# A change to a kernel

A Trainium2 kernel in raw Bass. Each change is traced through the code before it is run; then its result is given, and at the end why.

## The inputs

From the reference program:

~~~python
kernel_name = 'mk_conv_preact_d2_conv_nchw64_r2_781dd5'
~~~

The reference program's inputs, by name, type and shape:

~~~text
x: float32 [8, 32, 128, 128]
L0_conv_w_x_r: float32 [32, 32, 16]
L0_conv_w_x_i: float32 [32, 32, 16]
L0_conv_w_y_r: float32 [32, 32, 16]
L0_conv_w_y_i: float32 [32, 32, 16]
L0_conv_mix_w: float32 [32, 32]
L0_conv_mix_b: float32 [32]
L1_conv_w_om: float32 [27, 32, 3, 3]
L1_conv_b_om: float32 [27]
L1_conv_weight: float32 [32, 32, 3, 3]
L1_conv_bias: float32 [32]
~~~

## The kernel

This version passes the check below. Parts that the changes do not touch are left out, as marked.

~~~python
import itertools
import concourse.bass as bass
from concourse import mybir
from contextlib import ExitStack
fp32 = mybir.dt.float32
fp16 = mybir.dt.float16
i32 = mybir.dt.int32
u32 = mybir.dt.uint32
ALU = mybir.AluOpType
ACT = mybir.ActivationFunctionType
AX = mybir.AxisListType
C = 32
H = W = 128
IPG = 4
P = IPG * C
HW = H * W
MODES = 16
KS = 3
TAPS = KS * KS
REACH = 2
NSH = 2 * REACH + 1
REG_R, REG_C = 8, 16
TILE_R, TILE_C = 2, 8
TOP, LEFT = 3, 4
PADR = TOP + H + TOP
PADC = LEFT + W + LEFT
NT = W // TILE_C
NPAIR = H // TILE_R
PX = TILE_R * W
OMC = 3 * TAPS
OMG = IPG * C
SQ = NSH * NSH
BLK = 32
QUADS = P // BLK
ROUNDS = KS * TILE_R
RB = IPG * KS
RPX = RB * BLK
RW = QUADS * RPX
SLOT = IPG * NT
YXM = 3 * ROUNDS // TILE_R * RB
VGROUPS = [(0, 1, 2), (3, 4, 5), (6, 7, 8), (9, 10, 11), (12, 13), (14, 15)]
TAPC = TAPS * TILE_R * TILE_C
OM_AT, OMT_AT, CONV_AT = 0, 1, 4
T_AT = (1, 2, 3, 5)
HATS_AT = 2
V_ACT = (1, 1, 1, 0, 1, 1)
UNROLL = 2
NV2 = IPG * KS
BN_EPS = 1e-5
XCH = 512
NXC = HW // XCH
RPC = XCH // W
LOADS = 8
XHR = 8
def v_count(act, gi):
    return sum(1 for a in V_ACT[:gi] if a == act)
VN = [v_count(0, len(VGROUPS)), v_count(1, len(VGROUPS))]
def build(nc, g_count, x, wxr, wxi, wyr, wyi, mixt, mixb, womt, bom, wct, biasc,
          dft, inv, ident_d, perm, sel, cols, gtab, out):
    ctx = ExitStack()
    with ctx:
        def sb(name, shape, dt=fp32):
            return ctx.enter_context(nc.sbuf_tensor(name, shape, dt))
        def pb(name, shape, dt=fp32):
            return ctx.enter_context(nc.psum_tensor(name, shape, dt))
        def sem(name):
            return ctx.enter_context(nc.semaphore(name))
        x1_d = nc.dram_tensor("x1_scratch", (g_count * P, HW), fp32, kind="Internal").ap()
        xh_d = nc.dram_tensor("xh_scratch", (g_count * P, PADR * PADC), fp32, kind="Internal").ap()
        xt_d = nc.dram_tensor("xt_scratch", (g_count * IPG * HW, C), fp32, kind="Internal").ap()
        AW = ROUNDS * RW
        VW = NT * TAPC
        UW = TILE_R * 2 * TAPS * IPG * NSH
        OMW = IPG * TILE_R * PADC
# ... lines 75 to 77 left out
        X = [big[:, g * HW:(g + 1) * HW] for g in range(g_count)]
        A, VS, XT = areas[0:2], areas[2:4], areas[4:6]
        PT = areas[6].rearrange("p (s n) -> p s n", s=2)
        PH = areas[6].bitcast(fp16).rearrange("p (s n h) -> p s n h", s=2, h=2)
        U = areas[7].rearrange("p (i m k) -> p i m k", i=TILE_R, k=NSH)
        HT = areas[8].rearrange("p (s i m k) -> p s i m k", s=2, i=TILE_R, k=NSH)
        wino = areas[9].rearrange("p (s b r x) -> p s b r x", s=2, b=IPG, r=TILE_R)
        ident = sb("ident", [P, P])
        dft_s = sb("dft_s", [H, 2 * MODES])
        inv_s = sb("inv_s", [2 * MODES, H])
        wsp = sb("wsp", [C, 4, C * MODES])
        mwb = sb("mwb", [P, P])
        mixb_s = sb("mixb_s", [P, 1])
        wom = sb("wom", [KS * C, KS, C])
        bom_s = sb("bom_s", [OMG, 1])
        wc = sb("wc", [KS * C, KS, C])
        v2 = sb("v2", [KS * C, IPG, KS, PX])
        bias_s = sb("bias_s", [P, 1])
        perm_s = sb("perm_s", [P, P])
        sel_s = sb("sel_s", [P, (TILE_R + KS - 1) * (KS + 1), P], fp16)
        cols_s = sb("cols_s", [P, 4 + NSH])
        stats = sb("stats", [P, NXC, 6])
        mv = sb("mv", [P, 2, 2])
# ... lines 101 to 107 left out
        xx = sb("xx", [P, 2, 2, H])
        wm = sb("wm", [P, 2, P])
        strips = sb("strips", [P, PADC // TILE_C, REG_R, TILE_C])
        zero = sb("zero", [P, TOP * PADC])
        win = sb("win", [P, 2, REG_R, PADC])
        stg = win
        x1r = sb("x1r", [P, 2, PX])
        outs = sb("outs", [P, 2, PX])
        om_s = sb("om_s", [P, PX])
        msk = sb("msk", [P, TILE_R, TAPS * IPG])
        reach = sb("reach", [P, TILE_R, 2 * TAPS * IPG])
        prod = sb("prod", [P, 2, RB, SQ])
        halves = sb("halves", [P, 2, RPX])
        half = halves[:, :, :].rearrange("p s n -> p (s n)").bitcast(fp16) \
# ... lines 122 to 125 left out
        at = [0]
        def take(rows, n, dt=fp32):
            t = big[0:rows, at[0]:at[0] + n]
            at[0] += n
            return t if dt == fp32 else t.bitcast(dt)
# ... lines 131 to 151 left out
        g_val = take(P, 4 * TAPS * C)
        g_tmp = take(P, TAPS * C)
        g_acc = take(P, TAPS * C)
        g_vT = take(KS * C, KS * W)
        g_out = take(C, W)
        pE = pb("pE", [P, QUADS * 512])
        pD = [pE[:, i * 512:(i + 1) * 512] for i in range(2)]
        pH = [pE[:, i * 512:(i + 1) * 512] for i in range(2, 4)]
        pV = [pb(f"pV{i}", [P, 512]) for i in range(2)]
        pM = pb("pM", [P, 512])
        pR = pb("pR", [P, 512])
        ident_ld = sem("ident_ld")
        const_ld = sem("const_ld")
        zeroed = sem("zeroed")
        blocks_ld = sem("blocks_ld")
# ... lines 167 to 187 left out
        norm1 = sem("norm1")
        xh_done = sem("xh_done")
        xh_st = [sem(f"xh_st{i}") for i in range(2)]
        pad_st = sem("pad_st")
        win_ld = [sem(f"win_ld{i}") for i in range(2)]
        wino_ld = [sem(f"wino_ld{i}") for i in range(2)]
        v2_ld = sem("v2_ld")
        x1_ld = [sem(f"x1_ld{i}") for i in range(2)]
        out_st = [sem(f"out_st{i}") for i in range(2)]
        om_done = sem("om_done")
        om_act = sem("om_act")
        omT_done = sem("omT_done")
        sub_done = sem("sub_done")
        reach_done = sem("reach_done")
        msk_done = sem("msk_done")
# ... lines 203 to 210 left out
        e_act = sem("e_act")
        e_dve = sem("e_dve")
        strips_done = sem("strips_done")
        t_done = sem("t_done")
        xt_done = sem("xt_done")
        v_done = sem("v_done")
        v_act = sem("v_act")
        v_dve = sem("v_dve")
        conv_done = sem("conv_done")
        out_ready = sem("out_ready")
        reach_col = sem("reach_col")
        reach_row = sem("reach_row")
        flag_set = sem("flag_set")
        g_const = sem("g_const")
        g_row_ld = sem("g_row_ld")
        g_row_T = sem("g_row_T")
# ... lines 227 to 229 left out
        images = g_count * IPG
        kinds = ("load", "om", "act", "idx", "valT", "copy", "conv", "out", "store", "own")
        g_sem = [{k: sem(f"g_{k}{g}") for k in kinds} for g in range(g_count)]
        g_gather = [[sem(f"g_gather{i}_{m}") for m in range(4)] for i in range(images)]
        OWN = 31
        NCONST = 9
        NBLOCK = 4 * IPG + 2 * KS
        N_XH = H // XHR
        PAIRS = g_count * NPAIR
        LOADROWS = H // LOADS
        LOADCH = NXC // LOADS
        def wait(eng, s, v):
            if not (isinstance(v, int) and v <= 0):
                eng.wait_ge(s, v)
        def steps(eng, step):
            def peeled(first, end):
                for N in range(first, end):
                    step(N, N % 2, [0 <= N - k < PAIRS for k in range(4)], lambda n: divmod(n, NPAIR))
            peeled(0, 4)
            for g in range(g_count):
                first, loops = g * NPAIR + 4, (NPAIR - 5) // UNROLL
                with eng.Fori(0, loops) as j:
                    for q in range(UNROLL):
                        step(j * UNROLL + (first + q), q % 2, [True] * 4,
                             lambda n, g=g: (g, n - g * NPAIR))
                peeled(first + loops * UNROLL, (g + 1) * NPAIR + (4 if g + 1 < g_count else 3))
        def evacuate(q, gi):
            tiles = VGROUPS[gi]
            n = len(tiles)
            dst = VS[q].rearrange("p (k t n) -> p t k n", k=KS, t=NT)[:, tiles[0]:tiles[0] + n]
            return dst, pV[gi % 2][:, 0:n * TAPC].rearrange("p (t k n) -> p t k n", t=n, k=KS)
        def expanded(q, r, h):
            src = pE[:, h * 1024:(h + 1) * 1024].rearrange("p (a n) -> p a n", a=2)[:, :, 0:RPX]
            return A[q][:, r * RW + h * (RW // 2):r * RW + (h + 1) * (RW // 2)] \
                .rearrange("p (a n j) -> p a n j", a=2, j=2), src.rearrange("p a (j n) -> p a n j", j=2)
        def rounds(on, N, q, r, ahead):
            if r + ahead < ROUNDS:
                return (N - 1, 1 - q, r + ahead) if on[1] else None
            return (N, q, r + ahead - ROUNDS) if on[0] else None
        block = ctx.enter_context(nc.Block())
        @block.sync
        def _(sp):
            def load_images(g):
                xg = x[g * IPG:(g + 1) * IPG].rearrange("b c h w -> (b c) (h w)")
                for i in range(LOADS):
                    lo, hi = i * LOADROWS * W, (i + 1) * LOADROWS * W
                    sp.dma_start(X[g][:, lo:hi], xg[:, lo:hi]).then_inc(x_ld[g][i], 16)
            sp.dma_start(ident[:, :], ident_d).then_inc(ident_ld, 16)
            load_images(0)
            for dst, src in ((dft_s[:, :], dft), (inv_s[:, :], inv),
# ... lines 280 to 284 left out
                             (perm_s[:, :], perm), (sel_s[:, :, :], sel)):
                sp.dma_start(dst, src).then_inc(const_ld, 16)
            for g in range(1, g_count):
                load_images(g)
            sp.wait_ge(zeroed, 1)
            for b in range(IPG):
                r, m = slice(b * C, (b + 1) * C), slice(b * C, b * C + OMC)
                sp.dma_start(mwb[r, r], mixt).then_inc(blocks_ld, 16)
                sp.dma_start(mixb_s[r, :], mixb).then_inc(blocks_ld, 16)
                sp.dma_start(bom_s[m, :], bom).then_inc(blocks_ld, 16)
                sp.dma_start(bias_s[r, :], biasc).then_inc(blocks_ld, 16)
            for ky in range(KS):
                r, k = slice(ky * C, (ky + 1) * C), slice(ky * KS, (ky + 1) * KS)
                sp.dma_start(wom[r, :, 0:OMC], womt[k].rearrange("k c m -> c k m")).then_inc(blocks_ld, 16)
                sp.dma_start(wc[r, :, :], wct[k].rearrange("k c o -> c k o")).then_inc(blocks_ld, 16)
            for g in range(g_count):
                for edge in (0, TOP + H):
                    sp.dma_start(xh_d[g * P:(g + 1) * P, edge * PADC:(edge + TOP) * PADC],
                                 zero[:, :]).then_inc(pad_st, 16)
            for g in range(g_count):
                for i in range(LOADS):
                    lo, hi = i * LOADROWS * W, (i + 1) * LOADROWS * W
                    sp.wait_ge(x1_done, g * NXC + (i + 1) * LOADCH)
                    sp.dma_start(x1_d[g * P:(g + 1) * P, lo:hi], X[g][:, lo:hi]).then_inc(x1_st, 16)
                with sp.Fori(0, N_XH // 2) as j:
                    for q in range(2):
# ... lines 311 to 316 left out
            for q in range(2):
                sp.wait_ge(xh_st[q], 16 * (N_XH // 2) * g_count)
            def load_window(n, q, place):
                g, local = place(n)
                wait(sp, strips_done, n - 1)
                src = local * (TILE_R * PADC)
                sp.dma_start(win[:, q, :, :].rearrange("p a b -> p (a b)"),
                             xh_d[g * P:(g + 1) * P, bass.ds(src, REG_R * PADC)]).then_inc(win_ld[q], 16)
                wait(sp, om_done, n - 1)
                for ky in range(KS):
                    rows = xh_d[g * P:(g + 1) * P, bass.ds(src + (TOP - 1 + ky) * PADC, TILE_R * PADC)]
                    sp.dma_start(wino[ky * C:(ky + 1) * C, q, :, :, :].rearrange("c b r x -> c b (r x)"),
                                 rows.rearrange("(b c) n -> c b n", b=IPG)).then_inc(wino_ld[q], 16)
            def step(N, q, on, place):
                if isinstance(N, int) and N == 0:
                    load_window(0, 0, place)
                if not isinstance(N, int) or N + 1 < PAIRS:
                    load_window(N + 1, 1 - q, place)
                if on[3]:
                    g, local = place(N - 3)
                    sp.wait_ge(out_ready, N - 2)
                    sp.dma_start(out[g * P:(g + 1) * P, bass.ds(local * PX, PX)], outs[:, 1 - q, :]) \
                        .then_inc(out_st[1 - q], 16)
                if on[1]:
                    g, local = place(N - 1)
                    wait(sp, out_ready, N - 2)
                    sp.dma_start(x1r[:, 1 - q, :], x1_d[g * P:(g + 1) * P, bass.ds(local * PX, PX)]) \
                        .then_inc(x1_ld[1 - q], 16)
                if on[2]:
                    sp.wait_ge(v_act, (N - 1) * VN[1])
                    sp.wait_ge(v_dve, (N - 1) * VN[0])
                    wait(sp, conv_done, N - 2)
                    for b in range(IPG):
                        for ky in range(KS):
                            sp.dma_start(v2[ky * C:(ky + 1) * C, b, :, :].rearrange("c k n -> c (k n)"),
                                         VS[q][b * C:(b + 1) * C, ky * KS * PX:(ky + 1) * KS * PX]) \
                                .then_inc(v2_ld, 16)
            steps(sp, step)
            for q in range(2):
                sp.wait_ge(out_st[q], 16 * (NPAIR // 2) * g_count)
            sp.wait_ge(flag_set, 1)
            far = sp.value_load(flag_i[0:1, 0:1], min_val=0, max_val=1)
            with sp.If(far > 0):
                sp.dma_start(g_tab, gtab).then_inc(g_const, 16)
                sp.dma_start(g_bom, bom.rearrange("m o -> o m").to_broadcast([P, OMC])).then_inc(g_const, 16)
                sp.dma_start(g_wom, womt.rearrange("k c m -> c k m")).then_inc(g_const, 16)
                sp.dma_start(g_wc, wct.rearrange("(j k) c o -> (k c) j o", j=KS)).then_inc(g_const, 16)
                for g in range(g_count):
                    xt_v = xt_d[g * IPG * HW:(g + 1) * IPG * HW, :].rearrange("(i y x) c -> x y i c", i=IPG, y=H)
# ... lines 366 to 375 left out
                for i in range(images):
                    m = g_sem[i // IPG]
                    at0 = (i % IPG) * H
                    with sp.Fori(0, H) as y:
                        sp.dma_start(g_win.rearrange("p r x -> p (r x)"),
                                     xh_d[i * C:(i + 1) * C, bass.ds(y * PADC + (TOP - 1) * PADC, KS * PADC)]) \
                            .then_inc(m["load"], 16)
                        sp.dma_start(g_x1, x1_d[i * C:(i + 1) * C, bass.ds(y * W, W)]).then_inc(m["load"], 16)
                        sp.wait_ge(m["out"], y + (at0 + 1))
                        sp.nop(nofuse=True)
                        sp.dma_start(out[i * C:(i + 1) * C, bass.ds(y * W, W)], g_out).then_inc(m["store"], 16)
                        sp.wait_ge(m["store"], (y + (at0 + 1)) * 16)
                        sp.nop(nofuse=True)
# ... lines 389 to 394 left out
            def step(N, q, on, place):
                for r in range(ROUNDS):
                    ahead = rounds(on, N, q, r, 3)
                    if ahead:
                        n, qn, rn = ahead
                        i, ky = rn % TILE_R, rn // TILE_R
                        if rn == 0:
                            pool.wait_ge(hats_done, n + 1)
                        wait(pool, high_done, n * ROUNDS + rn - 1)
                        wait(pool, low_done, n * ROUNDS + rn - 1)
                        pool.nop(nofuse=True)
                        o = ky * RB
                        hy = HT[:, qn, i, o:o + RB, :].rearrange("p m (s o) -> p m s o", o=1)
                        hx = HT[:, qn, i, TAPS * IPG + o:TAPS * IPG + o + RB, :] \
                            .rearrange("p m (o s) -> p m o s", o=1)
                        nc.gpsimd.tensor_tensor(
                            prod[:, rn % 2, :, :].rearrange("p m (a b) -> p m a b", a=NSH),
                            hy.to_broadcast([P, RB, NSH, NSH]), hx.to_broadcast([P, RB, NSH, NSH]),
                            ALU.mult).then_inc(prod_done, 1)
                    ahead = rounds(on, N, q, r, 2)
                    if ahead:
                        n, qn, rn = ahead
                        pool.wait_ge(high_done, n * ROUNDS + rn + 1)
                        pool.nop(nofuse=True)
                        nc.gpsimd.tensor_tensor(half[:, rn % 2, :, 0:SQ, 1], prod[:, rn % 2, :, :],
                                                half[:, rn % 2, :, 0:SQ, 0], ALU.subtract).then_inc(low_done, 1)
                    if on[1] and r == 0:
                        n = N - 1
                        pool.wait_ge(win_ld[1 - q], (n - (1 - q)) * 8 + 16)
                        wait(pool, t_done, n * 4)
                        pool.nop(nofuse=True)
                        nc.gpsimd.tensor_copy(strips[:, :, :, :].rearrange("p s r x -> p r s x"),
                                              win[:, 1 - q, :, :].rearrange("p r (s x) -> p r s x", x=TILE_C))                             .then_inc(strips_done, 1)
                    if on[0] and r == HATS_AT:
                        pool.wait_ge(lin_done, N + 1)
                        pool.wait_ge(msk_done, N + 1)
                        pool.nop(nofuse=True)
                        hy = HT[:, q, :, 0:TAPS * IPG, :]
                        m = msk[:, :, :].rearrange("p i (m o) -> p i m o", o=1)
                        nc.gpsimd.tensor_tensor(hy, hy, m.to_broadcast([P, TILE_R, TAPS * IPG, NSH]),
                                                ALU.mult).then_inc(hats_done, 1)
# ... lines 436 to 454 left out
        def _(act):
            act.wait_ge(const_ld, 16 * NCONST)
            def deviation(g, n):
                act.wait_ge(aggr, n * g_count + g + 1)
                nc.scalar.activation(col1[:, g, 5 * n:5 * n + 1], mv[:, g, 1:2], ACT.Sqrt,
                                     bias=cols_s[:, 3:4]).then_inc(sd_done, 1)
            for g in range(g_count):
                deviation(g, 0)
            act.wait_ge(zeroed, 1)
            def normalize(g, j, q):
                nc.scalar.activation(
                    stg[:, q, :, LEFT:LEFT + W],
                    X[g][:, bass.ds(j * (2 * XHR * W) + q * XHR * W, XHR * W)]
                    .rearrange("p (a b) -> p a b", b=W),
                    ACT.Identity, bias=col1[:, g, 7:8], scale=col1[:, g, 6:7]).then_inc(xh_done, 1)
            for g in range(g_count):
                deviation(g, 1)
# ... lines 472 to 479 left out
                        act.wait_ge(xh_st[q], (j + g * (N_XH // 2)) * 16)
                        normalize(g, j, q)
            act.wait_ge(x1_st, 16 * LOADS * g_count)
            act.wait_ge(blocks_ld, 16 * NBLOCK)
            def step(N, q, on, place):
                for r in range(ROUNDS):
                    ahead = rounds(on, N, q, r, 2)
                    if ahead:
                        n, qn, rn = ahead
                        act.wait_ge(prod_done, n * ROUNDS + rn + 1)
                        wait(act, pt_done, n * ROUNDS + rn - 1)
                        nc.scalar.activation(half[:, rn % 2, :, 0:SQ, 0], prod[:, rn % 2, :, :],
                                             ACT.Copy).then_inc(high_done, 1)
                    if on[1]:
                        act.wait_ge(e_done, (N - 1) * ROUNDS + (r + 1))
                        if r == 0:
                            wait(act, v_done, (N - 2) * len(VGROUPS))
                        nc.scalar.activation(*expanded(1 - q, r, 0), ACT.Copy).then_inc(e_act, 1)
                    if on[0] and r == OM_AT:
                        act.wait_ge(om_done, N + 1)
                        wait(act, omT_done, N)
                        nc.scalar.activation(
                            om_s[:, :].rearrange("p (i j t) -> p i j t", i=TILE_R, t=NT),
                            pM[:, 0:PX].rearrange("p (i t j) -> p i j t", i=TILE_R, t=NT),
                            ACT.Identity, bias=bom_s[:, 0:1]).then_inc(om_act, 1)
                    if on[0] and r == OMT_AT + 1:
                        u = U.rearrange("p i m k -> p (i m k)")
                        act.wait_ge(sub_done, N + 1)
                        nc.scalar.activation(u, u, ACT.Abs).then_inc(abs_done, 1)
                        act.wait_ge(abs_done, N + 1)
                        wait(act, prod_done, (N - 1) * ROUNDS)
                        nc.scalar.activation(HT[:, q, :, :, :].rearrange("p i m k -> p (i m k)"), u, ACT.Relu,
                                             bias=cols_s[:, 1:2], scale=-1.0).then_inc(lin_done, 1)
                    if on[2] and V_ACT[r]:
                        act.wait_ge(v_done, (N - 2) * len(VGROUPS) + (r + 1))
                        if v_count(1, r) == 0:
                            wait(act, v2_ld, (N - 3) * (16 * NV2))
                        nc.scalar.activation(*evacuate(q, r), ACT.Copy).then_inc(v_act, 1)
                    if on[0] and r == OMT_AT:
                        act.wait_ge(omT_done, N + 1)
                        wait(act, hats_done, N)
                        nc.scalar.activation(
                            msk[:, :, :],
                            pM[:, 0:PX].rearrange("p (i m) -> p i m", i=TILE_R)[:, :, 2 * TAPS * IPG:3 * TAPS * IPG],
                            ACT.Sigmoid).then_inc(msk_done, 1)
                    if on[1] and r in T_AT:
                        k = T_AT.index(r)
                        act.wait_ge(t_done, (N - 1) * 4 + (k + 1))
                        if k == 0:
                            wait(act, v_done, (N - 3) * len(VGROUPS) + len(VGROUPS))
                        nc.scalar.activation(XT[1 - q][:, k * 512:(k + 1) * 512], pR[:, :],
                                             ACT.Copy).then_inc(xt_done, 1)
# ... lines 532 to 542 left out
        def _(dve):
            own = [0]
            def link(ins):
                own[0] += 1
                ins.then_inc(dve_own, 1)
                dve.wait_ge(dve_own, own[0])
# ... lines 549 to 608 left out
            for g in range(g_count):
                with dve.Fori(0, NXC // 2) as j:
                    for q in range(2):
# ... lines 612 to 621 left out
                        nc.vector.bn_stats(stats[:, bass.ds(k, 1), :].rearrange("p a b -> p (a b)"),
                                           X[g][:, bass.ds(j * (2 * XCH) + q * XCH, XCH)]).then_inc(x1_done, 1)
                dve.wait_ge(x1_done, (g + 1) * NXC)
                dve.wait_ge(sd_done, g_count)
# ... lines 626 to 633 left out
            def turn(n, rn):
                dve.wait_ge(low_done, n * ROUNDS + (rn + 1))
                wait(dve, e_done, n * ROUNDS + (rn - 1))
                nc.vector.transpose(PT[:, rn % 2, :], halves[:, rn % 2, :]) \
                    .then_inc(pt_done, 1)
            def step(N, q, on, place):
                for r in range(ROUNDS):
                    ahead = rounds(on, N, q, r, 1)
                    if ahead:
                        n, qn, rn = ahead
                        turn(n, rn)
                    if on[1]:
                        dve.wait_ge(e_done, (N - 1) * ROUNDS + (r + 1))
                        if r == 0:
                            wait(dve, v_done, (N - 2) * len(VGROUPS))
                        nc.vector.tensor_copy(*expanded(1 - q, r, 1)).then_inc(e_dve, 1)
                    if on[0] and r == OMT_AT:
                        dve.wait_ge(msk_done, N + 1)
                        wait(dve, lin_done, N)
                        wait(dve, reach_done, N)
                        off = pM[:, 0:PX].rearrange("p (i m) -> p i m", i=TILE_R)[:, :, 0:2 * TAPS * IPG]
                        shape = [P, TILE_R, 2 * TAPS * IPG, NSH]
                        grid = cols_s[:, 4:4 + NSH].rearrange("p (a b k) -> p a b k", a=1, b=1)
                        nc.vector.tensor_tensor(U,
                                                off.rearrange("p i (m o) -> p i m o", o=1).to_broadcast(shape),
                                                grid.to_broadcast(shape), ALU.subtract).then_inc(sub_done, 1)
                    if on[0] and r == HATS_AT:
                        dve.wait_ge(abs_done, N + 1)
                        nc.vector.tensor_tensor(reach[:, :, :], U[:, :, :, REACH], reach[:, :, :],
                                                ALU.max).then_inc(reach_done, 1)
                    if on[2] and not V_ACT[r]:
                        dve.wait_ge(v_done, (N - 2) * len(VGROUPS) + (r + 1))
                        if v_count(0, r) == 0:
                            wait(dve, v2_ld, (N - 3) * (16 * NV2))
                        nc.vector.tensor_copy(*evacuate(q, r)).then_inc(v_dve, 1)
                    if on[3] and r == CONV_AT:
                        n = N - 3
                        dve.wait_ge(conv_done, n + 1)
                        dve.wait_ge(x1_ld[1 - q], (n - (1 - q)) * 8 + 16)
                        m = (n - (1 - q)) * 8
                        if not (isinstance(m, int) and m == 0):
                            dve.wait_ge(out_st[1 - q], m)
                        nc.vector.scalar_tensor_tensor(out=outs[:, 1 - q, :], in0=pM[:, PX:2 * PX],
                                                       scalar=bias_s[:, 0:1], in1=x1r[:, 1 - q, :],
                                                       op0=ALU.add, op1=ALU.add).then_inc(out_ready, 1)
            steps(dve, step)
            dve.wait_ge(reach_done, NPAIR * g_count)
            link(nc.vector.tensor_reduce(rmax[:, :], reach[:, :, :].rearrange("p a b -> p (a b)"), AX.X, ALU.max))
            nc.vector.tensor_tensor(rmax[:, :], rmax[:, :], cols_s[:, 2:3], ALU.min).then_inc(reach_col, 1)
            dve.wait_ge(reach_row, 1)
            link(nc.vector.tensor_reduce(flag[:, 0:1], pM[0:1, 0:P], AX.X, ALU.max))
# ... lines 685 to 688 left out
            with dve.If(far > 0):
                dve.wait_ge(g_const, 64)
                for g in range(g_count):
                    with dve.Fori(0, H) as r:
                        dve.wait_ge(g_row_T, r + (g * H + 1))
                        nc.vector.tensor_copy(g_rowT, pM[:, 0:P]).then_inc(g_row_copied, 1)
                def v4(t):
                    return t.rearrange("p (a d k) -> p a d k", a=2, d=2)
# ... lines 697 to 701 left out
                        def chain(ins):
                            done[0] += 1
                            ins.then_inc(m["own"], 1)
                            dve.wait_ge(m["own"], y * OWN + (at0 * OWN + done[0]))
# ... lines 706 to 757 left out
        def _(pe):
# ... lines 759 to 761 left out
                def add_rows(k, start, stop):
                    return mm(pD[g][:, :], ident[:, :], X[g][:, bass.ds(k * XCH, XCH)], start=start, stop=stop)
# ... lines 764 to 814 left out
            def mix(g, j, q):
                mm(pD[q][:, :], wm[:, g, :], X[g][:, bass.ds(j * (2 * XCH) + q * XCH, XCH)],
                   start=True, stop=True).then_inc(mix_done, 1)
            for g in range(g_count):
                first = 0
# ... lines 820 to 823 left out
                with pe.Fori(first, NXC // 2) as j:
                    for q in range(2):
                        pe.wait_ge(x1_rows, j * 2 + (g * NXC + q - 1))
                        mix(g, j, q)
            pe.wait_ge(blocks_ld, 16 * NBLOCK)
            def expand(n, rn):
                pe.wait_ge(pt_done, n * ROUNDS + (rn + 1))
                wait(pe, e_act, n * ROUNDS + rn)
                wait(pe, e_dve, n * ROUNDS + rn)
                i, ky = rn % TILE_R, rn // TILE_R
                for ox in range(KS + 1):
                    slots = [(kx, ox - kx) for kx in range(KS - 1, -1, -1) if 0 <= ox - kx < 2]
                    for h, u in itertools.product(range(2), range(QUADS)):
                        part = slice(u * BLK, (u + 1) * BLK)
                        src = PH[part, rn % 2, :, h].rearrange("p (b m) -> p b m", b=IPG)
                        dst = pE[:, u * 512:u * 512 + RPX]
                        at = [(KS - 1 - kx) * BLK + j * NT for kx, j in slots]
                        to = [j * KS * SLOT + kx * SLOT for kx, j in slots]
                        if len(slots) == 1:
                            rhs = src[:, :, at[0]:at[0] + NT]
                            o = dst[:, to[0]:to[0] + SLOT]
                        else:
                            e = to[1] - to[0]
                            rhs = PH[part, rn % 2, :, h].rearrange("p (b a m) -> p a b m", b=IPG, a=2)
                            rhs = rhs[:, :, :, at[0]:at[0] + NT]
                            o = dst[:, to[0]:to[0] + 2 * e].rearrange("p (h n) -> p h n", h=2)[:, :, 0:SLOT]
                        last = mm(o, sel_s[part, (i + ky) * (KS + 1) + ox, :], rhs, start=(h == 0), stop=(h == 1))
                last.then_inc(e_done, 1)
            def step(N, q, on, place):
                for r in range(ROUNDS):
                    if on[1]:
                        expand(N - 1, r)
                    if on[2]:
                        n = N - 2
                        tiles = VGROUPS[r]
                        if r == 0:
                            pe.wait_ge(e_act, n * ROUNDS + ROUNDS)
                            pe.wait_ge(e_dve, n * ROUNDS + ROUNDS)
                            pe.wait_ge(xt_done, n * 4 + 4)
                        before = r - 2 if r >= 2 else len(VGROUPS) - 2 + r
                        a = V_ACT[before]
                        wait(pe, (v_dve, v_act)[a], (n if r >= 2 else n - 1) * VN[a] + v_count(a, before) + 1)
                        av = A[q].rearrange("p (m n j) -> p n m j", n=SLOT, j=2)
                        for t in tiles:
                            o = (t - tiles[0]) * TAPC
                            for b in range(IPG):
                                last = mm(pV[r % 2][b * C:(b + 1) * C, o:o + TAPC],
                                          XT[q][:, t * P + b * C:t * P + (b + 1) * C],
                                          av[:, b * NT + t, :, :], start=True, stop=True)
                        last.then_inc(v_done, 1)
                    if on[0] and r == OM_AT:
                        wait(pe, sub_done, N)
                        wait(pe, msk_done, N)
                        wait(pe, out_ready, N - 3)
                        pe.wait_ge(wino_ld[q], (N - q) * (8 * KS) + 16 * KS)
                        for kx in range(KS):
                            x0 = LEFT - 1 + kx
                            for b in range(IPG):
                                last = mm(pM[b * C:(b + 1) * C, 0:PX], wom[:, kx, :],
                                          wino[0:KS * C, q, b, :, x0:x0 + W],
                                          start=(kx == 0), stop=(kx == KS - 1))
                        last.then_inc(om_done, 1)
                    if on[3] and r == CONV_AT:
                        n = N - 3
                        pe.wait_ge(v2_ld, (n + 1) * (16 * NV2))
                        wait(pe, out_ready, n)
                        if on[0]:
                            pe.wait_ge(sub_done, N + 1)
                            pe.wait_ge(msk_done, N + 1)
                        for kx in range(KS):
                            for b in range(IPG):
                                last = mm(pM[b * C:(b + 1) * C, PX:2 * PX]
                                          .rearrange("p (i t j) -> p t i j", i=TILE_R, t=NT), wc[:, kx, :],
                                          v2[:, b, :, :].rearrange("p k n -> p (k n)")
                                          .rearrange("p (m k j) -> p m k j", k=KS, j=2)[:, :, kx, :],
                                          start=(kx == 0), stop=(kx == KS - 1))
                        last.then_inc(conv_done, 1)
                    if on[0] and r == OMT_AT:
                        pe.wait_ge(om_act, N + 1)
                        for i in range(TILE_R):
                            last = mm(pM[:, i * P:(i + 1) * P], om_s[:, i * W:(i + 1) * W], perm_s[:, :],
                                      start=True, stop=True)
                        last.then_inc(omT_done, 1)
                    if on[1] and r in T_AT:
                        n = N - 1
                        t4 = T_AT.index(r)
                        wait(pe, xt_done, n * 4 + t4)
                        if t4 == 0:
                            pe.wait_ge(strips_done, n + 1)
                        for u in range(4):
                            t = 4 * t4 + u
                            last = nc.tensor.transpose(pR[:, u * P:(u + 1) * P],
                                                       strips[:, t:t + 2, :, :].rearrange("p s r x -> p (s r x)"),
                                                       ident[:, :])
                        last.then_inc(t_done, 1)
            steps(pe, step)
            pe.wait_ge(reach_col, 1)
            pe.wait_ge(out_ready, NPAIR * g_count)
            nc.tensor.transpose(pM[0:1, 0:P], rmax[:, :], ident[:, :]).then_inc(reach_row, 1)
            pe.wait_ge(flag_set, 1)
            far = pe.value_load(flag_i[0:1, 0:1], min_val=0, max_val=1)
            with pe.If(far > 0):
                pe.wait_ge(g_const, 64)
                for g in range(g_count):
                    with pe.Fori(0, H) as r:
                        pe.wait_ge(g_row_ld, (r + (g * H + 1)) * 16)
                        nc.tensor.transpose(pM[:, 0:P], g_row, ident[:, :]).then_inc(g_row_T, 1)
                for i in range(images):
                    m = g_sem[i // IPG]
# ... lines 933 to 989 left out
def kernel(x, L0_conv_w_x_r, L0_conv_w_x_i, L0_conv_w_y_r, L0_conv_w_y_i, L0_conv_mix_w, L0_conv_mix_b,
# ... lines 991 to 1009 left out
    args = [nc.dram_tensor("in_" + k, arrays[k].shape, mybir.dt.from_np(arrays[k].dtype),
                           kind="ExternalInput").ap() for k in names]
    out = nc.dram_tensor("out", (n * C, HW), fp32, kind="ExternalOutput").ap()
# ... lines 1013 to 1016 left out
~~~

## The check

Each version is built for the chip and then run in the instruction-level simulator with its race detector on. The run must end, and the outputs must be finite and agree with the reference within bounds. A version can fail by a data race, a semaphore race, a deadlock, NaN or inf, wrong values, a read of memory that it has not written, or a refusal by the build. The simulator fills memory that was never written with NaN and refuses most reads of bytes that still belong to an earlier tile.

## Change 1, to the kernel above

~~~diff
--- before.py
+++ after.py
@@ -40,12 +40,11 @@
 YXM = 3 * ROUNDS // TILE_R * RB
 VGROUPS = [(0, 1, 2), (3, 4, 5), (6, 7, 8), (9, 10, 11), (12, 13), (14, 15)]
 TAPC = TAPS * TILE_R * TILE_C
-OM_AT, OMT_AT, CONV_AT = 0, 1, 4
+OM_AT, OMT_AT = 0, 1
 T_AT = (1, 2, 3, 5)
 HATS_AT = 2
 V_ACT = (1, 1, 1, 0, 1, 1)
 UNROLL = 2
-NV2 = IPG * KS
 BN_EPS = 1e-5
 XCH = 512
 NXC = HW // XCH
@@ -90,8 +89,7 @@
         mixb_s = sb("mixb_s", [P, 1])
         wom = sb("wom", [KS * C, KS, C])
         bom_s = sb("bom_s", [OMG, 1])
-        wc = sb("wc", [KS * C, KS, C])
-        v2 = sb("v2", [KS * C, IPG, KS, PX])
+        wc = sb("wc", [P, TAPS, C])
         bias_s = sb("bias_s", [P, 1])
         perm_s = sb("perm_s", [P, P])
         sel_s = sb("sel_s", [P, (TILE_R + KS - 1) * (KS + 1), P], fp16)
@@ -111,8 +109,8 @@
         zero = sb("zero", [P, TOP * PADC])
         win = sb("win", [P, 2, REG_R, PADC])
         stg = win
-        x1r = sb("x1r", [P, 2, PX])
-        outs = sb("outs", [P, 2, PX])
+        x1r = sb("x1r", [P, 2 * PX])
+        outs = sb("outs", [P, IPG, W])
         om_s = sb("om_s", [P, PX])
         msk = sb("msk", [P, TILE_R, TAPS * IPG])
         reach = sb("reach", [P, TILE_R, 2 * TAPS * IPG])
@@ -155,6 +153,7 @@
         g_vT = take(KS * C, KS * W)
         g_out = take(C, W)
         pE = pb("pE", [P, QUADS * 512])
+        pC = pE[:, :].rearrange("p (a n) -> p a n", a=QUADS)[:, :, RPX:RPX + W]
         pD = [pE[:, i * 512:(i + 1) * 512] for i in range(2)]
         pH = [pE[:, i * 512:(i + 1) * 512] for i in range(2, 4)]
         pV = [pb(f"pV{i}", [P, 512]) for i in range(2)]
@@ -191,9 +190,8 @@
         pad_st = sem("pad_st")
         win_ld = [sem(f"win_ld{i}") for i in range(2)]
         wino_ld = [sem(f"wino_ld{i}") for i in range(2)]
-        v2_ld = sem("v2_ld")
-        x1_ld = [sem(f"x1_ld{i}") for i in range(2)]
-        out_st = [sem(f"out_st{i}") for i in range(2)]
+        x1_ld = sem("x1_ld")
+        out_st = sem("out_st")
         om_done = sem("om_done")
         om_act = sem("om_act")
         omT_done = sem("omT_done")
@@ -217,7 +215,8 @@
         v_act = sem("v_act")
         v_dve = sem("v_dve")
         conv_done = sem("conv_done")
-        out_ready = sem("out_ready")
+        out_act = sem("out_act")
+        out_dve = sem("out_dve")
         reach_col = sem("reach_col")
         reach_row = sem("reach_row")
         flag_set = sem("flag_set")
@@ -233,7 +232,7 @@
         g_gather = [[sem(f"g_gather{i}_{m}") for m in range(4)] for i in range(images)]
         OWN = 31
         NCONST = 9
-        NBLOCK = 4 * IPG + 2 * KS
+        NBLOCK = 5 * IPG + KS
         N_XH = H // XHR
         PAIRS = g_count * NPAIR
         LOADROWS = H // LOADS
@@ -256,8 +255,8 @@
         def evacuate(q, gi):
             tiles = VGROUPS[gi]
             n = len(tiles)
-            dst = VS[q].rearrange("p (k t n) -> p t k n", k=KS, t=NT)[:, tiles[0]:tiles[0] + n]
-            return dst, pV[gi % 2][:, 0:n * TAPC].rearrange("p (t k n) -> p t k n", t=n, k=KS)
+            dst = VS[q].rearrange("p (k t n) -> p t k n", k=TAPS, t=NT)[:, tiles[0]:tiles[0] + n]
+            return dst, pV[gi % 2][:, 0:n * TAPC].rearrange("p (t k n) -> p t k n", t=n, k=TAPS)
         def expanded(q, r, h):
             src = pE[:, h * 1024:(h + 1) * 1024].rearrange("p (a n) -> p a n", a=2)[:, :, 0:RPX]
             return A[q][:, r * RW + h * (RW // 2):r * RW + (h + 1) * (RW // 2)] \
@@ -293,10 +292,10 @@
                 sp.dma_start(mixb_s[r, :], mixb).then_inc(blocks_ld, 16)
                 sp.dma_start(bom_s[m, :], bom).then_inc(blocks_ld, 16)
                 sp.dma_start(bias_s[r, :], biasc).then_inc(blocks_ld, 16)
+                sp.dma_start(wc[r, :, :], wct.rearrange("k c o -> c k o")).then_inc(blocks_ld, 16)
             for ky in range(KS):
                 r, k = slice(ky * C, (ky + 1) * C), slice(ky * KS, (ky + 1) * KS)
                 sp.dma_start(wom[r, :, 0:OMC], womt[k].rearrange("k c m -> c k m")).then_inc(blocks_ld, 16)
-                sp.dma_start(wc[r, :, :], wct[k].rearrange("k c o -> c k o")).then_inc(blocks_ld, 16)
             for g in range(g_count):
                 for edge in (0, TOP + H):
                     sp.dma_start(xh_d[g * P:(g + 1) * P, edge * PADC:(edge + TOP) * PADC],
@@ -332,28 +331,20 @@
                     load_window(0, 0, place)
                 if not isinstance(N, int) or N + 1 < PAIRS:
                     load_window(N + 1, 1 - q, place)
-                if on[3]:
+                if on[3] and q == 0:
+                    g, local = place(N - 4)
+                    sp.wait_ge(out_act, N - 2)
+                    sp.wait_ge(out_dve, N - 2)
+                    rows = out[g * P:(g + 1) * P, bass.ds(local * PX, 2 * PX)] \
+                        .rearrange("(b o) (r x) -> r o b x", b=IPG, x=W)
+                    for k in range(2 * TILE_R):
+                        sp.dma_start(rows[k], outs[k * C:(k + 1) * C, :, :]).then_inc(out_st, 16)
+                if on[2] and q == 1:
                     g, local = place(N - 3)
-                    sp.wait_ge(out_ready, N - 2)
-                    sp.dma_start(out[g * P:(g + 1) * P, bass.ds(local * PX, PX)], outs[:, 1 - q, :]) \
-                        .then_inc(out_st[1 - q], 16)
-                if on[1]:
-                    g, local = place(N - 1)
-                    wait(sp, out_ready, N - 2)
-                    sp.dma_start(x1r[:, 1 - q, :], x1_d[g * P:(g + 1) * P, bass.ds(local * PX, PX)]) \
-                        .then_inc(x1_ld[1 - q], 16)
-                if on[2]:
-                    sp.wait_ge(v_act, (N - 1) * VN[1])
-                    sp.wait_ge(v_dve, (N - 1) * VN[0])
-                    wait(sp, conv_done, N - 2)
-                    for b in range(IPG):
-                        for ky in range(KS):
-                            sp.dma_start(v2[ky * C:(ky + 1) * C, b, :, :].rearrange("c k n -> c (k n)"),
-                                         VS[q][b * C:(b + 1) * C, ky * KS * PX:(ky + 1) * KS * PX]) \
-                                .then_inc(v2_ld, 16)
+                    wait(sp, conv_done, N - 3)
+                    sp.dma_start(x1r[:, :], x1_d[g * P:(g + 1) * P, bass.ds(local * PX, 2 * PX)]).then_inc(x1_ld, 16)
             steps(sp, step)
-            for q in range(2):
-                sp.wait_ge(out_st[q], 16 * (NPAIR // 2) * g_count)
+            sp.wait_ge(out_st, 64 * (NPAIR // 2) * g_count)
             sp.wait_ge(flag_set, 1)
             far = sp.value_load(flag_i[0:1, 0:1], min_val=0, max_val=1)
             with sp.If(far > 0):
@@ -483,6 +474,11 @@
             act.wait_ge(blocks_ld, 16 * NBLOCK)
             def step(N, q, on, place):
                 for r in range(ROUNDS):
+                    if on[3] and q == 0 and r == 1:
+                        act.wait_ge(conv_done, N - 2)
+                        wait(act, out_st, (N - 4) * 32)
+                        nc.scalar.activation(outs[:, 0:2, :], pC[:, 0:2, :], ACT.Identity,
+                                             bias=bias_s[:, 0:1]).then_inc(out_act, 2)
                     ahead = rounds(on, N, q, r, 2)
                     if ahead:
                         n, qn, rn = ahead
@@ -512,8 +508,8 @@
                                              bias=cols_s[:, 1:2], scale=-1.0).then_inc(lin_done, 1)
                     if on[2] and V_ACT[r]:
                         act.wait_ge(v_done, (N - 2) * len(VGROUPS) + (r + 1))
-                        if v_count(1, r) == 0:
-                            wait(act, v2_ld, (N - 3) * (16 * NV2))
+                        if v_count(1, r) == 0 and q == 0:
+                            wait(act, conv_done, N - 2)
                         nc.scalar.activation(*evacuate(q, r), ACT.Copy).then_inc(v_act, 1)
                     if on[0] and r == OMT_AT:
                         act.wait_ge(omT_done, N + 1)
@@ -638,6 +634,11 @@
                     .then_inc(pt_done, 1)
             def step(N, q, on, place):
                 for r in range(ROUNDS):
+                    if on[3] and q == 0 and r == 1:
+                        dve.wait_ge(conv_done, N - 2)
+                        wait(dve, out_st, (N - 4) * 32)
+                        nc.vector.tensor_scalar(outs[:, 2:4, :], pC[:, 2:4, :], bias_s[:, 0:1], None,
+                                                ALU.add).then_inc(out_dve, 2)
                     ahead = rounds(on, N, q, r, 1)
                     if ahead:
                         n, qn, rn = ahead
@@ -663,19 +664,9 @@
                                                 ALU.max).then_inc(reach_done, 1)
                     if on[2] and not V_ACT[r]:
                         dve.wait_ge(v_done, (N - 2) * len(VGROUPS) + (r + 1))
-                        if v_count(0, r) == 0:
-                            wait(dve, v2_ld, (N - 3) * (16 * NV2))
+                        if v_count(0, r) == 0 and q == 0:
+                            wait(dve, conv_done, N - 2)
                         nc.vector.tensor_copy(*evacuate(q, r)).then_inc(v_dve, 1)
-                    if on[3] and r == CONV_AT:
-                        n = N - 3
-                        dve.wait_ge(conv_done, n + 1)
-                        dve.wait_ge(x1_ld[1 - q], (n - (1 - q)) * 8 + 16)
-                        m = (n - (1 - q)) * 8
-                        if not (isinstance(m, int) and m == 0):
-                            dve.wait_ge(out_st[1 - q], m)
-                        nc.vector.scalar_tensor_tensor(out=outs[:, 1 - q, :], in0=pM[:, PX:2 * PX],
-                                                       scalar=bias_s[:, 0:1], in1=x1r[:, 1 - q, :],
-                                                       op0=ALU.add, op1=ALU.add).then_inc(out_ready, 1)
             steps(dve, step)
             dve.wait_ge(reach_done, NPAIR * g_count)
             link(nc.vector.tensor_reduce(rmax[:, :], reach[:, :, :].rearrange("p a b -> p (a b)"), AX.X, ALU.max))
@@ -853,6 +844,24 @@
                 for r in range(ROUNDS):
                     if on[1]:
                         expand(N - 1, r)
+                    if on[3] and q == 0 and r == 0:
+                        pe.wait_ge(v_act, (N - 2) * VN[1])
+                        pe.wait_ge(v_dve, (N - 2) * VN[0])
+                        pe.wait_ge(x1_ld, N * 8 - 16)
+                        wait(pe, out_act, N - 4)
+                        wait(pe, out_dve, N - 4)
+                        for k in range(TAPS + 1):
+                            kx, ky = divmod(k, KS)
+                            for b, d, i in itertools.product(range(IPG), range(2), range(TILE_R)):
+                                c, row = slice(b * C, (b + 1) * C), d * TILE_R + i
+                                if k < TAPS:
+                                    w, rhs = wc[c, ky * KS + kx, :], VS[d][c, k * PX:(k + 1) * PX] \
+                                        .rearrange("p (t i x) -> p i t x", t=NT, i=TILE_R)[:, i]
+                                else:
+                                    w, rhs = ident[c, c], x1r[c, row * W:(row + 1) * W].rearrange("p (t x) -> p t x", t=NT)
+                                last = mm(pC[row * C:(row + 1) * C, b, :].rearrange("p (t x) -> p t x", t=NT), w, rhs,
+                                          start=(k == 0), stop=(k == TAPS))
+                        last.then_inc(conv_done, 2)
                     if on[2]:
                         n = N - 2
                         tiles = VGROUPS[r]
@@ -863,18 +872,18 @@
                         before = r - 2 if r >= 2 else len(VGROUPS) - 2 + r
                         a = V_ACT[before]
                         wait(pe, (v_dve, v_act)[a], (n if r >= 2 else n - 1) * VN[a] + v_count(a, before) + 1)
-                        av = A[q].rearrange("p (m n j) -> p n m j", n=SLOT, j=2)
+                        av = A[q].rearrange("p (r k n j) -> p n r k j", k=KS, n=SLOT, j=2)
                         for t in tiles:
                             o = (t - tiles[0]) * TAPC
                             for b in range(IPG):
-                                last = mm(pV[r % 2][b * C:(b + 1) * C, o:o + TAPC],
+                                last = mm(pV[r % 2][b * C:(b + 1) * C, o:o + TAPC]
+                                          .rearrange("p (k m j) -> p m k j", k=KS, j=2),
                                           XT[q][:, t * P + b * C:t * P + (b + 1) * C],
-                                          av[:, b * NT + t, :, :], start=True, stop=True)
+                                          av[:, b * NT + t, :, :, :], start=True, stop=True)
                         last.then_inc(v_done, 1)
                     if on[0] and r == OM_AT:
                         wait(pe, sub_done, N)
                         wait(pe, msk_done, N)
-                        wait(pe, out_ready, N - 3)
                         pe.wait_ge(wino_ld[q], (N - q) * (8 * KS) + 16 * KS)
                         for kx in range(KS):
                             x0 = LEFT - 1 + kx
@@ -883,21 +892,6 @@
                                           wino[0:KS * C, q, b, :, x0:x0 + W],
                                           start=(kx == 0), stop=(kx == KS - 1))
                         last.then_inc(om_done, 1)
-                    if on[3] and r == CONV_AT:
-                        n = N - 3
-                        pe.wait_ge(v2_ld, (n + 1) * (16 * NV2))
-                        wait(pe, out_ready, n)
-                        if on[0]:
-                            pe.wait_ge(sub_done, N + 1)
-                            pe.wait_ge(msk_done, N + 1)
-                        for kx in range(KS):
-                            for b in range(IPG):
-                                last = mm(pM[b * C:(b + 1) * C, PX:2 * PX]
-                                          .rearrange("p (i t j) -> p t i j", i=TILE_R, t=NT), wc[:, kx, :],
-                                          v2[:, b, :, :].rearrange("p k n -> p (k n)")
-                                          .rearrange("p (m k j) -> p m k j", k=KS, j=2)[:, :, kx, :],
-                                          start=(kx == 0), stop=(kx == KS - 1))
-                        last.then_inc(conv_done, 1)
                     if on[0] and r == OMT_AT:
                         pe.wait_ge(om_act, N + 1)
                         for i in range(TILE_R):
@@ -918,7 +912,8 @@
                         last.then_inc(t_done, 1)
             steps(pe, step)
             pe.wait_ge(reach_col, 1)
-            pe.wait_ge(out_ready, NPAIR * g_count)
+            pe.wait_ge(out_act, NPAIR * g_count)
+            pe.wait_ge(out_dve, NPAIR * g_count)
             nc.tensor.transpose(pM[0:1, 0:P], rmax[:, :], ident[:, :]).then_inc(reach_row, 1)
             pe.wait_ge(flag_set, 1)
             far = pe.value_load(flag_i[0:1, 0:1], min_val=0, max_val=1)
~~~

### Trace

1. Inventory, in diff order.
 - Constants: CONV_AT and NV2 go.
 - Buffers: wc becomes [P, 9, C]; v2 goes; x1r is [P, 512]; outs is [P, 4, 128].
 - PSUM: new view pC lies in pE, columns RPX:RPX+W of each of four banks.
 - Semaphores: x1_ld and out_st become single; v2_ld and out_ready go; out_act and out_dve arrive; NBLOCK is 5*IPG+KS.
 - evacuate splits by k=TAPS.
 - SP: wc loads per b, output stores in fours on even steps, x1r load on odd steps.
 - ACT and DVE: new reads of pC at r == 1; the VS write guards now use conv_done.
 - PE: convolution of two pairs at r == 0 after `expand(N - 1, r)`; V matmuls reorder columns; om loses the out_ready wait; the old conv goes; tail waits change.

2. Do the loads and counts of constants agree? blocks_ld gets 5 DMAs for each of 4 b, plus 3 wom loads: 23. NBLOCK = 20+3 = 23. wc is written on all 128 partitions as c, tap, o, and PE waits for blocks_ld before its steps. Tap index `ky * KS + kx` is the old `wct[k]` slice order. Counts agree.

3. Is the column order through VS right? A is 9216 wide; splitting by k=3, n=64, j=2 leaves r=24 = (ky, i, u). Output column is kx*48 + m*2 + j, with m = ky*8+i*4+u, so kx*48 + ky*16 + i*8 + (2u+j). Read as k=9, n=16, this gives k = kx*3+ky and n = (i, x). The conv uses `kx, ky = divmod(k, KS)` and `(t i x)` with 16*2*8 = 256. Values match. Three tiles take 432 columns, within one bank. At most three free dims per operand.

4. Pairs and VS reuse. The conv runs at even N from 4 to PAIRS+2 and handles pairs N-4 (VS[0]) and N-3 (VS[1]). At N=4 it waits v_act >= 10 and v_dve >= 2, with VN = [1, 5]: pairs 0 and 1 evacuated. The next writer of VS[0] is ACT at N=4, r=0, which waits conv_done >= 2; the conv adds 2. DVE's only group, r=3, has v_count(0, 3) = 0 and waits too. Step 5's VS[1] writes sit later on the same queues behind that wait. At N=64 the value is 62, after 31 convs. Ordered.

5. x1r. At N=3 SP loads pairs 0 and 1; the conv at N=4 waits x1_ld >= 16. At N=5 SP waits conv_done >= 2 before overwriting; N=6 waits 32. One DMA is in flight on that semaphore, so no partial count can meet the wait. `place(N - 4)` in the loop starts at g*64, so it stays within its group. This one holds.

6. outs and stores. Out_act and out_dve gain 2 per conv. SP at N=4 waits both >= 2, then issues four stores (64). At N=6 the writers wait (6-4)*32 = 64, the whole sum of the previous four. rows[k] is (o, b, x), as is outs[k*C:(k+1)*C]. The final wait is 64*32*g_count. PE's tail waits NPAIR*g_count = 64 per group, reached by 32 convs. Fine.

7. Could the waits form a cycle? PE at N waits out_act N-4, given by ACT in step N-2 at r=1 after conv_done N-4. ACT at N, r=1 waits conv_done N-2, given by PE at r=0, which needs earlier V evacuations, out reads, SP's load of step N-1 and, through `expand(N - 1, 0)` ahead of it, pt_done, e_act and e_dve counts from step N-1. SP's stores at N wait for out reads of step N, while the window for N+1 was already issued. No cycle.

8. Accumulation in pC. RPX = 12*32 = 384, so columns 384:512 of bank b. For each b and row the output is bank b, quadrant row; k runs outermost, so each bank x quadrant holds one open group over ten matmuls. Expand groups finish before and after in PE order. Row tile b writes only bank b, and expand's row tile u writes only bank u, so row tiles do not meet in a bank. The ident block adds x1r correctly.

9. Which other engines touch those banks while the conv writes? On PE at step N, r=0, `expand(N - 1, r)` ends in `last.then_inc(e_done, 1)`, value (N-1)*6+1. For N=4 that is 19. The conv follows directly. Its waits are v_act >= 10, v_dve >= 2, x1_ld >= 16; out_act and out_dve have value 0 and vanish. None is e_act or e_dve at 19.
 ACT, on e_done >= 19, runs `expanded(1 - q, r, 0)`, reading pE columns 0:384 of banks 0 and 1. DVE reads banks 2 and 3 likewise. The conv's first 16 matmuls write columns 384:512 of all four banks, in all four quadrants.
 Is there an indirect order? The v_act and v_dve counts come from step 3, issued before these reads. x1_ld comes from SP at step 3. expand(3, 0) waited e_act >= 18 only, the previous round. The next PE wait for 19 is in expand(3, 1), after the conv. Nothing orders PE's conv writes with the two reads.

10. Does disjointness of columns close it? By the Trainium skill's PSUM page, a TensorE write and a ScalarE or VectorE read on one bank x 32-partition quadrant collide even at disjoint columns; order must be by bank. The reads span 128 partitions, so every quadrant is shared. The removed code held to this: its conv waited `sub_done, N + 1` and `msk_done, N + 1`, though it wrote only columns PX:2*PX of pM.

11. The second new pair: the reads of pC at r == 1. ACT waits conv_done >= 2 and reads banks 0 and 1. PE's expand(3, 1) waits pt_done >= 20, e_act >= 19 and e_dve >= 19. ACT gives e_act 19 at r=0, before the pC read; DVE's turn(3, 1) is also issued at r=0, before its pC read. So PE may write columns 0:384 of the same banks while ACT and DVE read pC. out_act is not waited for there. The same exposure recurs.

12. Remaining: dropping `out_ready` before om is sound, since pM no longer holds conv results. A and XT guards are unchanged. The bodies of mm and lines left out (constants) do not add a wait between expand and the conv in the printed lines.

13. Weighing: values, counts and buffer reuse are consistent. The fault is at N=4, r=0, the first conv, where e_done releases both readers as PE begins 160 matmuls in their banks; overlap is expected on practically every schedule. The forecast is a PSUM bank conflict, reported as a race, before any output is compared.

Verdict before the run: it fails with a data race (chance of passing: 14 in 100).

### Result

The version failed with a data race.

~~~text
PsumBankConflict: PSUM bank conflict (core 0): Activation READ(pE) and the earlier PE WRITE(pE) both use PSUM bank 0, partitions 0-31, and nothing orders them: the earlier instruction is PE instruction #1139 and engine Activation is only synchronized with PE instructions through #1138.
Prior Instruction I-8436 :  PE Matmult wait:S[out_dve]>=R[PE_tmp_8378] out=[dt.float32@pE_set+384:[[2048, 32], [1, 128]]] in=[dt.float32@big_set+18432:[[32768, 32], [16, 16], [1, 8]], dt.float32@wc_set:[[288, 32], [1, 32]]] start_tensor_calc=True stop_tensor_calc=False tile_size=(32, 32) tile_position=(0, 0) 
Current Instruction I-3026 : ACT Activation wait:S[v_done]>=R[Activation_tmp_3023] out=[dt.float32@big_set+9216:[[32768, 128], [1, 768]]] in=[dt.float32@pE_set:[[2048, 128], [512, 2], [1, 192], [192, 2]], 0, 1, 0] func=ActivationFunctionType.Copy  update:S[e_act]++1
~~~

## Trying a fix

Step 9 names this fault: I-8436 is the conv's first matmul, PE #1139, writing bank 0, partitions 0-31; I-3026 is ACT's `expanded` read, ordered only through #1138. A repair needs both e_act and e_dve waits before the conv, and, for step 11, out_act and out_dve waits before the next `expand`.

~~~diff
--- before.py
+++ after.py
@@ -844,4 +844,7 @@
                 for r in range(ROUNDS):
                     if on[1]:
+                        if on[3] and q == 0 and r == 1:
+                            pe.wait_ge(out_act, N - 2)
+                            pe.wait_ge(out_dve, N - 2)
                         expand(N - 1, r)
                     if on[3] and q == 0 and r == 0:
@@ -851,4 +854,7 @@
                         wait(pe, out_act, N - 4)
                         wait(pe, out_dve, N - 4)
+                        if on[1]:
+                            pe.wait_ge(e_act, (N - 1) * ROUNDS + 1)
+                            pe.wait_ge(e_dve, (N - 1) * ROUNDS + 1)
                         for k in range(TAPS + 1):
                             kx, ky = divmod(k, KS)
~~~

At N=4 the conv waits for 19 on both expansion counts, and `expand(3, 1)` waits for 2 on both output counts. Both readers reach those increments using only PE work of round 0, so no cycle appears. At the last conv `on[1]` is false; step PAIRS+1 has already waited for every expansion read. The remaining risk is a fault behind the bank conflict, in the new layouts or a left-out line; the traced counts make success more likely. Chance of passing: 85 in 100.

The patched version passed the check.

The run passes with both pairs of waits in place; it does not show that either pair alone would pass, and the patched version was not run on a chip. The patch cures the fault by order and gives up the overlap of the convolution with round 0's copies. "using only PE work of round 0" is false: ACT's round 0 copy also waits for `v_done` at (N - 2) * 6, from earlier steps, and from N=6 the output reads need SP's stores.

## Why change 1 failed

The deciding rule, from the Trainium skill's PSUM page, is order by bank and quadrant. Before the change pE held only expansions in these steps, and `expand` itself waited for `e_act` and `e_dve` of the round before; the convolution wrote pM behind waits of its own. On a chip the skill page gives PSUM_COLLISION, status 1004 and mostly wrong data for the reader if the accesses overlap; not run here.

The trace in hindsight. Steps 9 and 10 decided it and name the reported pair. One detail of step 9 is false: "out_act and out_dve have value 0 and vanish". `peeled(0, 4)` ends at N = 3, so N = 4 is the first `Fori` trip, N is not an int, and `wait` emits both; the message shows `S[out_dve]>=R[PE_tmp_8378]` on the matmul. They are met at 0, so the finding stands. Step 11's second fault, expand(3, 1) against the pC reads, follows from the code but is unreported; the patched version closes it with its waits at N - 2. Step 12 leans on the left-out `mm`; the message confirms that nothing there ordered this pair.

To carry over. When a new matmul output is placed in spare columns of a PSUM bank that another engine evacuates, check that the new write is ordered after that evacuation, and the next write to the bank after the new output's readers, wherever the accesses share a 32-partition quadrant of the bank, since disjoint columns give no protection there.
